# A change to a kernel

A Trainium2 kernel in raw Bass. Each change is traced through the code before it is run; then its result is given, and at the end why.

## The inputs

From the reference program:

~~~python
kernel_name = 'mk_adj_ffn_d1_adj_r2_300630'
_drawn_inputs = setup_inputs
def setup_inputs(seed: int=0):
    np.random.seed(seed)
    _w = jnp.asarray
    def _rec_inputs():
        import jax
        import jax.numpy as jnp
        _gk = jax.random.key(seed)
        x = -0.0002928 + 1 * jax.random.normal(jax.random.fold_in(_gk, 1), (64, 128, 128), jnp.float32)
        _a = jax.random.bernoulli(jax.random.fold_in(_gk, 2), 0.0625, (64, 128, 128))
        adj = _a.astype(jnp.int32)
        return (x, adj)
    x, adj = _rec_inputs()
    def _L0_gnn_setup():
        import jax, jax.numpy as jnp
        import numpy as np
        NEG_INF = -9000000000000000.0
        ALPHA = 0.2
        key = jax.random.key(seed)
        k1, k2, k3, k4 = jax.random.split(key, 4)
        B, N, Fin, Fout = (8, 1024, 128, 128)
        h = jax.random.normal(k1, (B, N, Fin), dtype=jnp.float32)
        adj = jax.random.randint(k2, (B, N, N), 0, 2, dtype=jnp.int32)
        W = jax.random.normal(k3, (Fin, Fout), dtype=jnp.float32) * 0.05
        a = jax.random.normal(k4, (2 * Fout, 1), dtype=jnp.float32) * 0.05
        return {'h': h, 'adj': adj, 'W': W, 'a': a}
    _L0_gnn_all = _L0_gnn_setup()
    _L0_gnn_in = {k: v for k, v in _L0_gnn_all.items() if k in ('W', 'a')}
    del _L0_gnn_all
    def _L0_ffn_setup():
        import jax, jax.numpy as jnp
        import numpy as np
        B, T, D, H, E = (16, 2048, 128, 256, 8)
        key = jax.random.key(seed)
        ks = jax.random.split(key, 5)
        x = jax.random.normal(ks[0], (B, T, D), dtype=jnp.float32)
        gate_w = jax.random.normal(ks[1], (D, E), dtype=jnp.float32) * 0.02
        gate_b = jnp.zeros((E,), dtype=jnp.float32)
        W1 = jax.random.normal(ks[2], (E, D, H), dtype=jnp.float32) * 0.02
        b1 = jnp.zeros((E, H), dtype=jnp.float32)
        W2 = jax.random.normal(ks[3], (E, H, D), dtype=jnp.float32) * 0.02
        b2 = jnp.zeros((E, D), dtype=jnp.float32)
        return {'x': x, 'gate_w': gate_w, 'gate_b': gate_b, 'W1': W1, 'b1': b1, 'W2': W2, 'b2': b2}
    _L0_ffn_all = _L0_ffn_setup()
    _L0_ffn_in = {k: v for k, v in _L0_ffn_all.items() if k in ('gate_w', 'gate_b', 'W1', 'b1', 'W2', 'b2')}
    del _L0_ffn_all
    return {'x': x, 'adj': adj, 'L0_gnn_W': _L0_gnn_in['W'], 'L0_gnn_a': _L0_gnn_in['a'], 'L0_ffn_gate_w': _L0_ffn_in['gate_w'], 'L0_ffn_gate_b': _L0_ffn_in['gate_b'], 'L0_ffn_W1': _L0_ffn_in['W1'], 'L0_ffn_b1': _L0_ffn_in['b1'], 'L0_ffn_W2': _L0_ffn_in['W2'], 'L0_ffn_b2': _L0_ffn_in['b2']}
def setup_inputs(seed=0):
    import zlib
    import numpy as np
    out = dict(_drawn_inputs(seed))
    spreads = {'L0_ffn_gate_b': (0.0, 0.49), 'L0_ffn_b1': (0.0, 0.8), 'L0_ffn_b2': (0.0, 0.365)}
    factors = {'L0_ffn_gate_w': 2.783, 'L0_ffn_W1': 6.515, 'L0_ffn_W2': 5.918}
    for name, (base, spread) in spreads.items():
        noise = np.random.default_rng([zlib.crc32(name.encode()), seed]).standard_normal(out[name].shape)
        drawn = base * np.exp(spread * noise) if base else spread * noise
        out[name] = jnp.asarray(drawn.astype(out[name].dtype))
    for name, factor in factors.items():
        out[name] = (out[name] * factor).astype(out[name].dtype)
    return out
~~~

## The kernel

This version passes the check below. Parts that the changes do not touch are left out, as marked.

~~~python
from contextlib import ExitStack
import concourse.bass as bass
from concourse import mybir
F32 = mybir.dt.float32
F32R = mybir.dt.float32r
BF16 = mybir.dt.bfloat16
I32 = mybir.dt.int32
ALU = mybir.AluOpType
ACT = mybir.ActivationFunctionType
AX_X = mybir.AxisListType.X
P = 128
GB = 8
E = 8
HC = 2
NC = E * (E - 1) // 2
REGION = 65 * P
NT = 64 + NC - 1
WE = P + 8 + 2 + 8
WK = P + 8 + 2
ROW = 133
SHIFT, RSTD, CWA, CWB, TOK = 128, 129, 130, 131, 132
B1 = HC * P
W2C = B1 + HC
B2C = W2C + HC * P
WCOLS = B2C + P
XR = 8
WR = 3
NO_TOKEN = 1 << 20
HALF_MASK = -(2.0 ** 52)
SLOPE = 0.2
XB = 5
WB = 3
BOUNDED = "the table holds numbers of experts, 0 to 7"
EPS = 1e-5
def build(nc, x, adj, W, a, gate_w, gate_b, W1, b1, W2, b2, out, sorted_rows):
    NG = x.shape[0] // GB
    N_GRAPHS = x.shape[0]
# ... lines 38 to 40 left out
    with ExitStack() as ctx:
        def sb(name, shape, dt=F32):
            return ctx.enter_context(nc.sbuf_tensor(name, shape, dt))
        def sem(name):
            return ctx.enter_context(nc.semaphore(name))
        wh_ps = ctx.enter_context(nc.psum_tensor("wh_ps", [P, 3, 512], F32))
        at_ps = ctx.enter_context(nc.psum_tensor("at_ps", [P, 3, 512], F32))
        q_ps = ctx.enter_context(nc.psum_tensor("q_ps", [P, 1024], F32))
# ... lines 49 to 52 left out
        earlier = sb("earlier", [P, P], BF16)
# ... lines 54 to 65 left out
        minus_half = sb("minus_half", [P, 2 * GB])
# ... lines 67 to 75 left out
        b2_raw = sb("b2_raw", [65, E, P])
        b2_part = sb("b2_part", [65, E, P], BF16)
        b2_rest = sb("b2_rest", [65, E, P])
        experts = sb("experts", [P, E, WCOLS])
# ... lines 80 to 83 left out
        bn = sb("bn", [P, 2 * GB, 6])
        stat = sb("stat", [P, 6, 2 * GB])
        minus_mean = sb("minus_mean", [P, GB, 2])
        rstd = sb("rstd", [P, 2, 2 * GB])
        bn_start = sb("bn_start", [P, 4, GB, 6])
        stat_start = sb("stat_start", [P, 5, GB])
        rstd_start = sb("rstd_start", [P, 4, GB])
        xT = sb("xT", [P, GB, P])
        wh = sb("wh", [P, WB, GB, WK + 1])
# ... lines 93 to 125 left out
        consts = sem("consts")
# ... lines 127 to 131 left out
        b2_loaded = sem("b2_loaded")
        centre_ready = sem("centre_ready")
        filled = sem("filled")
        setup_pe = sem("setup_pe")
        setup_act = sem("setup_act")
        b2_step = sem("b2_step")
        start_step = sem("start_step")
        ln_step = sem("ln_step")
        rstd_start_ready = sem("rstd_start_ready")
        rstd_ready = sem("rstd_ready")
        mask_ready = sem("mask_ready")
        xT_done = sem("xT_done")
        xT_ready = sem("xT_ready")
        wh_done = sem("wh_done")
        wh_ready = sem("wh_ready")
# ... lines 147 to 150 left out
        scores_copied = sem("scores_copied")
# ... lines 152 to 155 left out
        probsT_ready = sem("probsT_ready")
# ... lines 157 to 164 left out
        place_step = sem("place_step")
        rows_sorted = sem("rows_sorted")
# ... lines 167 to 179 left out
        o_stored = [sem(f"o_stored{k}") for k in range(XR)]
        LS = 4
        LN = 4
        RT = 20
        PL = 3
        OS = 2
        def bank(ps, g):
            return ps[:, g // 3, :], g % 3
        block = ctx.enter_context(nc.Block())
        @block.sync
        def _(sp):
            def load_x(g):
                if g >= XB:
                    sp.wait_ge(x1_ready, g - XB + 1)
                sp.dma_start(xin[:, g % XB, :, :], x_v[g]).then_inc(x_loaded[g % XB], 16)
            def load_adj(g):
                if g >= 2:
                    sp.wait_ge(mask_ready, g - 1)
                sp.dma_start(adj_sb[:, g % 2, :].rearrange("n (g m) -> n g m", g=GB), adj_v[g])\
                    .then_inc(adj_loaded[g % 2], 16)
# ... lines 200 to 207 left out
            load_adj(1)
            load_x(2)
            sp.dma_start(gb_row[:, :], gate_b.rearrange("(o e) -> o e", o=1).broadcast_to([P, E])).then_inc(gb_loaded, 16)
            sp.dma_start(experts[:, :, 0:B1], W1.rearrange("e d h -> d e h")).then_inc(experts_loaded, 16)
            w2_v = W2.rearrange("e (c p) d -> c p e d", c=HC)
            for c in range(HC):
                sp.dma_start(experts[:, :, W2C + c * P:W2C + (c + 1) * P], w2_v[c]).then_inc(experts_loaded, 16)
            b2_v = b2.rearrange("(o e) d -> o e d", o=1)
            sp.wait_ge(filled, 2)
            for k in range(3):
                sp.dma_start(b2_raw[32 * k:32 * k + 1, :, :], b2_v).then_inc(b2_loaded, 16)
            load_x(3)
            load_x(4)
            for g in range(2, NG):
                load_adj(g)
                if g + 3 < NG:
                    load_x(g + 3)
            sp.dma_start(sorted_rows.rearrange("(c r) w -> r c w", r=REGION)[0:P],
                         no_row[:, None, :].broadcast_to([P, NC, ROW])).then_inc(no_rows_stored, 16)
            sp.wait_ge(no_rows_stored, 16)
            sp.wait_ge(rows_sorted, 16 * N_GRAPHS)
            sp.wait_ge(table_ready, 1)
# ... lines 230 to 237 left out
        def _(pool):
            def rstd_of_start(g):
                pool.wait_ge(start_step, LS * g + LS)
                nc.gpsimd.tensor_tensor(rstd_start[:, g, :], stat_start[:, 4, :], minus_half[:, 0:GB], ALU.pow)\
                    .then_inc(rstd_start_ready, 1)
# ... lines 243 to 255 left out
            nc.gpsimd.affine_select(out=selector[:, :, :], in_=selector_raw[:, :, :], compare_op=ALU.not_equal,
                                    fill=1.0, base=-2 * GB, pattern=[[-1, 2 * GB], [0, P]], channel_multiplier=1)\
                .then_inc(consts, 2)
            nc.gpsimd.memset(wh[:, :, :, WK:WK + 1], 1.0)
            nc.gpsimd.memset(chosen[:, GB, :], 0.0)
            nc.gpsimd.affine_select(out=earlier[:, :], in_=ones_bf[:, 0:P], compare_op=ALU.is_gt, fill=0.0, base=0,
                                    pattern=[[1, P]], channel_multiplier=-1)
# ... lines 263 to 278 left out
            def sort_rows(first, last):
                for t in range(first, last):
                    nc.gpsimd.indirect_dma_start(
                        out=sorted_rows, out_offset=bass.IndirectOffsetOnAxis(ap=pos[:, t:t + 1], axis=0),
                        in_=rows[:, t, :], in_offset=None).then_inc(rows_sorted, 16)
            def rstd_of(i):
                w = GB if i + 4 >= NG else 2 * GB
                pool.wait_ge(ln_step, LN * i + LN)
                if i >= 2:
                    pool.wait_ge(wh_ready, min(i + 3, NG))
                nc.gpsimd.tensor_tensor(rstd[:, i % 2, 0:w], stat[:, 5, 0:w], minus_half[:, 0:w], ALU.pow)\
                    .then_inc(rstd_ready, 1)
            for g in range(1, 4):
                rstd_of_start(g)
            for i in range(NG):
                if i >= 2:
                    pool.wait_ge(place_step, PL * (i - 1))
                    sort_rows((i - 2) * GB, (i - 2) * GB + 4)
                rstd_of(i)
                if i >= 2:
                    sort_rows((i - 2) * GB + 4, (i - 1) * GB)
            for i in range(NG - 2, NG):
                pool.wait_ge(place_step, PL * (i + 1))
                sort_rows(i * GB, (i + 1) * GB)
            for n in range(NT):
                pool.wait_ge(o_step, OS * n + OS)
                nc.gpsimd.indirect_dma_start(
                    out=out_v, out_offset=bass.IndirectOffsetOnAxis(ap=xt[:, n % XR, TOK:TOK + 1].bitcast(I32), axis=0),
# ... lines 307 to 309 left out
        def _(act):
            def make_mask(g):
                act.wait_ge(adj_loaded[g % 2], 16 * (g // 2) + 16)
                if g >= 2:
                    act.wait_ge(scores_done, 2 * (g - 1))
                nc.scalar.activation(mask[:, g % 2, :], adj_sb[:, g % 2, :], ACT.Sign, bias=half_col[:, :], scale=-1.0)\
                    .then_inc(mask_ready, 1)
            def copy_xT(g, h):
                act.wait_ge(xT_done, 2 * g + h + 1)
                if g >= 1:
                    act.wait_ge(wh_done, g)
                nc.scalar.activation(xT[:, 4 * h:4 * h + 4, :].rearrange("d g n -> d (g n)"), q_ps[:, h * 512:(h + 1) * 512],
                                     ACT.Copy).then_inc(xT_ready, 1)
            def copy_wh(g):
                act.wait_ge(wh_done, g + 1)
                if g < 4:
                    act.wait_ge(rstd_start_ready, g + 1)
                    by = rstd_start[:, g, :]
                else:
                    act.wait_ge(rstd_ready, g - 3)
                    by = rstd[:, g % 2, GB:2 * GB]
                if g >= WB:
                    act.wait_ge(attn_done, 3 * (g - WB + 1))
                if g == 0:
                    act.wait_ge(consts, 14)
                for k in range(GB):
                    src, o = bank(wh_ps, k)
                    nc.scalar.activation(wh[:, g % WB, k, 0:WK], src[:, o * WE:o * WE + WK], ACT.Copy, scale=by[:, k:k + 1])
                nc.scalar.activation(x_gate[:, g * GB:g * GB + 6, :].rearrange("n (b k) e -> n b k e", b=2),
                                     wh_ps[:, 0:2, 0:3 * WE].rearrange("n b (k c) -> n b k c", k=3)[:, :, :, WK:WE], ACT.Copy)
                nc.scalar.activation(x_gate[:, g * GB + 6:g * GB + 8, :],
                                     wh_ps[:, 2, 0:2 * WE].rearrange("n (k c) -> n k c", k=2)[:, :, WK:WE], ACT.Copy)\
                    .then_inc(wh_ready, 1)
            def copy_s(g):
                act.wait_ge(s_done, g + 1)
                if g >= 1:
                    act.wait_ge(scores_done, 2 * g)
                nc.scalar.activation(s_rows[:, :], q_ps[0:32, 0:P], ACT.Copy).then_inc(s_ready, 1)
            def copy_scores(g, h):
                act.wait_ge(scores_done, 2 * g + h + 1)
                if g >= 1:
                    act.wait_ge(lrelu_ready, 2 * (g - 1) + h + 1)
                nc.scalar.activation(scores[:, h * 512:(h + 1) * 512], q_ps[:, h * 512:(h + 1) * 512], ACT.Copy)\
                    .then_inc(scores_copied, 1)
# ... lines 354 to 363 left out
            def copy_probsT(g, h):
                act.wait_ge(probsT_done, 2 * g + h + 1)
                if g >= 1 and h == 0:
                    act.wait_ge(attn_done, 3 * g)
                nc.scalar.activation(probsT[:, 4 * h:4 * h + 4, :].rearrange("m g n -> m (g n)"),
                                     q_ps[:, h * 512:(h + 1) * 512], ACT.Copy).then_inc(probsT_ready, 1)
            def exp_router(g):
                act.wait_ge(router_step, RT * g + 5)
                nc.scalar.activation(r_exp[:, :, :], logits[:, g * GB:(g + 1) * GB, :], ACT.Exp).then_inc(router_exp, 1)
            def copy_rank(g):
                act.wait_ge(rank_done, g + 1)
                if g >= 2:
                    act.wait_ge(place_step, PL * (g - 1))
                nc.scalar.activation(rank[:, g % 2, :, :].rearrange("n g c -> n (g c)"), q_ps[:, 0:(GB + 1) * NC], ACT.Copy)\
                    .then_inc(rank_ready, 1)
            act.wait_ge(setup_pe, 2)
            nc.scalar.activation(w_ext[:, 0:P], wh_ps[:, 0, 0:P], ACT.Copy)
            nc.scalar.activation(wT[:, :], wh_ps[:, 0, P:2 * P], ACT.Copy)
            nc.scalar.activation(w_ext[:, WK:WE], wh_ps[:, 0, 2 * P:2 * P + E], ACT.Copy)
# ... lines 383 to 389 left out
            copy_xT(0, 1)
            make_mask(0)
            copy_wh(0)
            copy_s(0)
            copy_scores(0, 0)
            copy_scores(0, 1)
            copy_xT(1, 0)
            copy_xT(1, 1)
            make_mask(1)
            for i in range(NG):
                if 1 <= i and i + 1 < NG:
                    copy_s(i + 1)
                exp(i)
                if 1 <= i and i + 1 < NG:
                    copy_scores(i + 1, 0)
                    copy_scores(i + 1, 1)
                copy_probsT(i, 0)
                copy_probsT(i, 1)
                if i == 0:
                    copy_wh(1)
                    copy_s(1)
                    copy_scores(1, 0)
                    copy_scores(1, 1)
                    copy_xT(2, 0)
                    copy_xT(2, 1)
                if i + 2 < NG:
                    copy_wh(i + 2)
                if i >= 2:
                    copy_rank(i - 2)
                if i >= 1:
                    exp_router(i - 1)
                if i + 3 < NG:
                    copy_xT(i + 3, 0)
                    copy_xT(i + 3, 1)
                if i + 2 < NG:
                    make_mask(i + 2)
            copy_rank(NG - 2)
            exp_router(NG - 1)
            copy_rank(NG - 1)
            act.wait_ge(table_done, 1)
            nc.scalar.activation(tile_rows[0:1, :, :].rearrange("o k n -> o (k n)"), wh_ps[0:1, 2, 0:3 * P], ACT.Copy)\
                .then_inc(table_ready, 1)
# ... lines 432 to 447 left out
            def normalise(n):
                act.wait_ge(xt_loaded[n % XR], 16 * (n // XR) + 16)
                if n >= 2:
                    act.wait_ge(xnT_done, n - 1)
                t = xt[:, n % XR, :]
                nc.scalar.activation(xn[:, n % 2, :], t[:, 0:P], ACT.Identity, bias=t[:, SHIFT:SHIFT + 1],
                                     scale=t[:, RSTD:RSTD + 1]).then_inc(xn_ready, 1)
            normalise(0)
            normalise(1)
            copy_xnT(0)
            normalise(2)
# ... lines 459 to 465 left out
        def _(dve):
            def stats_at_start(g):
                dve.wait_ge(x_loaded[g], 16)
                for k in range(GB):
                    last = nc.vector.bn_stats(bn_start[:, g, k, :], xin[:, g, k, :])
                last.then_inc(start_step, 1)
                if g >= 1:
                    dve.wait_ge(rstd_start_ready, g)
                dve.wait_ge(start_step, LS * g + 1)
                nc.vector.tensor_tensor(stat_start[:, 0, :], bn_start[:, g, :, 1], bn_start[:, g, :, 4], ALU.subtract)
                nc.vector.tensor_tensor(stat_start[:, 1, :], bn_start[:, g, :, 2], bn_start[:, g, :, 5], ALU.add)\
                    .then_inc(start_step, 1)
                dve.wait_ge(start_step, LS * g + 2)
                nc.vector.scalar_tensor_tensor(out=stat_start[:, 2, :], in0=stat_start[:, 0, :], scalar=0.25,
                                               in1=stat_start[:, 0, :], op0=ALU.mult, op1=ALU.mult)
                nc.vector.tensor_scalar(stat_start[:, 3, :], stat_start[:, 1, :], 1.0 / P, EPS, ALU.mult, ALU.add)\
                    .then_inc(start_step, 1)
                dve.wait_ge(start_step, LS * g + 3)
                nc.vector.tensor_tensor(stat_start[:, 4, :], stat_start[:, 2, :], stat_start[:, 3, :], ALU.add)\
                    .then_inc(start_step, 1)
            def split_s(g):
                dve.wait_ge(wh_ready, g + 1)
                if g >= 1:
                    dve.wait_ge(s_done, g)
                cols = wh[:, g % WB, :, P + E:P + E + 2].rearrange("n g w -> n w g")
                nc.vector.tensor_copy(s_cols[:, 0, :, :], cols).then_inc(split_step, 1)
                dve.wait_ge(split_step, 2 * g + 1)
                nc.vector.tensor_tensor(s_cols[:, 1, :, :], cols, s_cols[:, 0, :, :].bitcast(F32), ALU.subtract)\
                    .then_inc(split_step, 1)
# ... lines 495 to 501 left out
            def row_max(g, h):
                dve.wait_ge(lrelu_ready, 2 * g + h + 1)
                nc.vector.tensor_reduce(less_max[:, 4 * h:4 * h + 4],
                                        lrelu[:, h * 512:(h + 1) * 512].rearrange("n (g m) -> n g m", g=4), AX_X, ALU.max,
                                        negate=True).then_inc(max_ready, 1)
            def softmax_shift(g):
                leaky(g, 0)
                leaky(g, 1)
                row_max(g, 0)
                row_max(g, 1)
            def row_sums(g, b):
                n = 3 if b < 2 else 2
                dve.wait_ge(attn_done, 3 * g + b + 1)
                nc.vector.reciprocal(rowinv[:, 3 * b:3 * b + n],
                                     at_ps[:, b, 0:n * (WK + 1)].rearrange("n (k c) -> n k c", k=n)[:, :, WK])\
                    .then_inc(rowinv_ready, 1)
            def x1(g, k):
                if k % 3 == 0:
                    dve.wait_ge(rowinv_ready, 3 * g + k // 3 + 1)
                src, o = bank(at_ps, k)
                last = nc.vector.scalar_tensor_tensor(
                    out=rows[:, g * GB + k, 0:P], in0=src[:, o * (WK + 1):o * (WK + 1) + P],
                    scalar=rowinv[:, k:k + 1], in1=xin[:, g % XB, k, :], op0=ALU.mult, op1=ALU.add)
                if k == GB - 1:
                    last.then_inc(x1_ready, 1)
# ... lines 527 to 535 left out
            def of_x1(i, k):
                if k == 0:
                    dve.wait_ge(x1_ready, i + 1)
                last = nc.vector.bn_stats(bn[:, k, :], rows[:, i * GB + k, 0:P])
                if k == GB - 1 and i + 4 >= NG:
                    last.then_inc(ln_step, 1)
            def of_x(i, k):
# ... lines 543 to 546 left out
                if k == GB - 1:
                    last.then_inc(ln_step, 1)
            def norms(i):
                w = GB if i + 4 >= NG else 2 * GB
                if i >= 1:
                    dve.wait_ge(rstd_ready, i)
                dve.wait_ge(ln_step, LN * i + 1)
                nc.vector.tensor_tensor(stat[:, 0, 0:w], bn[:, 0:w, 1], bn[:, 0:w, 4], ALU.subtract)
                nc.vector.tensor_tensor(stat[:, 1, 0:GB], bn[:, 0:GB, 1], bn[:, 0:GB, 4], ALU.add)
                nc.vector.tensor_tensor(stat[:, 2, 0:w], bn[:, 0:w, 2], bn[:, 0:w, 5], ALU.add).then_inc(ln_step, 1)
                dve.wait_ge(ln_step, LN * i + 2)
                nc.vector.scalar_tensor_tensor(out=stat[:, 3, 0:w], in0=stat[:, 0, 0:w], scalar=0.25, in1=stat[:, 0, 0:w],
                                               op0=ALU.mult, op1=ALU.mult)
                nc.vector.tensor_scalar(minus_mean[:, :, 0], stat[:, 1, 0:GB], -0.5, None, ALU.mult)
                nc.vector.tensor_scalar(stat[:, 4, 0:w], stat[:, 2, 0:w], 1.0 / P, EPS, ALU.mult, ALU.add)\
                    .then_inc(ln_step, 1)
                dve.wait_ge(ln_step, LN * i + 3)
                nc.vector.tensor_tensor(stat[:, 5, 0:w], stat[:, 3, 0:w], stat[:, 4, 0:w], ALU.add).then_inc(ln_step, 1)
            m1, k1, total, p1, e2, p2, k2, df, qa, qb, hi, lo, tri, cls = (small[:, j, :] for j in range(14))
            kk, tt, ex = key[:, :, :], top[:, :, :], r_exp[:, :, :]
            places = place[:, None, :].broadcast_to([P, GB, E])
            def over_e(t):
                return t[:, :, None].broadcast_to([P, GB, E])
            def of(t, g):
                return t[:, g * GB:(g + 1) * GB]
            def step(g, n):
                dve.wait_ge(router_step, RT * g + n)
            def gate_sum(g):
                dve.wait_ge(rstd_ready, g + 1)
                dve.wait_ge(logits_ready, g + 1)
                by = rstd[:, g % 2, 0:GB]
                nc.vector.tensor_tensor(rows[:, g * GB:(g + 1) * GB, SHIFT:RSTD + 1], minus_mean[:, :, :],
                                        by[:, :, None].broadcast_to([P, GB, 2]), ALU.mult)
                nc.vector.tensor_tensor(of(logits, g), of(logits, g), of(x_gate, g), ALU.add).then_inc(router_step, 1)
            def gate_scale(g):
                step(g, 1)
                nc.vector.tensor_tensor(of(logits, g), of(logits, g), over_e(rstd[:, g % 2, 0:GB]), ALU.mult)\
                    .then_inc(router_step, 1)
            def gate_bias(g):
                step(g, 2)
                nc.vector.tensor_tensor(of(logits, g), of(logits, g), gb_row[:, None, :].broadcast_to([P, GB, E]), ALU.add)\
                    .then_inc(router_step, 1)
# ... lines 589 to 645 left out
            def slots(g):
                dve.wait_ge(rank_ready, g + 1)
                nc.vector.tensor_tensor(slot[:, :, :], rank[:, g % 2, 0:GB, :], chosen[:, 0:GB, :], ALU.mult)\
                    .then_inc(place_step, 1)
            def sum_slots(g):
                dve.wait_ge(place_step, PL * g + 1)
                nc.vector.tensor_reduce(pos_f[:, :], slot[:, :, :], AX_X, ALU.add).then_inc(place_step, 1)
            def store_slots(g):
                dve.wait_ge(place_step, PL * g + 2)
                nc.vector.tensor_copy(pos[:, g * GB:(g + 1) * GB], pos_f[:, :]).then_inc(place_step, 1)
            def rows_and_first(i):
                h = i - 1
                row_sums(i, 0)
                x1(i, 0)
                x1(i, 1)
                x1(i, 2)
                row_sums(i, 1)
                gate_sum(h)
                x1(i, 3)
                gate_scale(h)
                x1(i, 4)
                gate_bias(h)
                x1(i, 5)
                row_sums(i, 2)
                gate_max(h)
                x1(i, 6)
                gate_shift(h)
                x1(i, 7)
                first_keys(h)
                gates(i)
                first_place(h)
# ... lines 677 to 720 left out
            nc.vector.memset(b2_raw[:, :, :], 0.0).then_inc(filled, 1)
            dve.wait_ge(consts, 2)
            nc.vector.tensor_scalar(centre[:, :], ident[:, :], -1.0 / P, None, ALU.add).then_inc(centre_ready, 1)
            stats_at_start(0)
            dve.wait_ge(consts, 14)
            dve.wait_ge(gb_loaded, 16)
            stats_at_start(1)
            split_s(0)
            softmax_shift(0)
            for i in range(NG):
                if i == 0:
                    for b in range(3):
                        row_sums(0, b)
                        for k in range(3 * b, min(3 * b + 3, GB)):
                            x1(0, k)
                    gates(0)
                    split_s(1)
                    stats_at_start(2)
                    stats_at_start(3)
                    softmax_shift(1)
                    for k in range(GB):
                        of_x1(0, k)
                    for k in range(GB):
                        of_x(0, k)
                    norms(0)
                    split_s(2)
                else:
                    rows_and_first(i)
                    if i + 1 < NG:
                        softmax_shift(i + 1)
                    if i + 2 < NG:
                        split_s(i + 2)
                    norms_and_second(i)
                if i == 0:
                    nc.vector.memset(experts[:, :, B2C:WCOLS], 0.0).then_inc(b2_step, 1)
                    dve.wait_ge(b2_loaded, 48)
                    dve.wait_ge(b2_step, 1)
                    nc.vector.tensor_copy(b2_part[:, :, :], b2_raw[:, :, :]).then_inc(b2_step, 1)
                    dve.wait_ge(b2_step, 2)
                    nc.vector.tensor_copy(experts[0:1, :, B2C:WCOLS], b2_part[0:1, :, :])
                    nc.vector.tensor_tensor(b2_rest[:, :, :], b2_raw[:, :, :], b2_part[:, :, :], ALU.subtract)\
                        .then_inc(b2_step, 1)
                    dve.wait_ge(b2_step, 3)
                    nc.vector.tensor_copy(b2_part[:, :, :], b2_rest[:, :, :]).then_inc(b2_step, 1)
                    dve.wait_ge(b2_step, 4)
                    nc.vector.tensor_copy(experts[32:33, :, B2C:WCOLS], b2_part[32:33, :, :])
                    nc.vector.tensor_tensor(b2_raw[:, :, :], b2_rest[:, :, :], b2_part[:, :, :], ALU.subtract)\
                        .then_inc(b2_step, 1)
                    dve.wait_ge(b2_step, 5)
                    nc.vector.tensor_copy(experts[64:65, :, B2C:WCOLS], b2_raw[64:65, :, :]).then_inc(b2_step, 1)
            slots(NG - 2)
            sum_slots(NG - 2)
            store_slots(NG - 2)
            gate_sum(NG - 1)
            gate_scale(NG - 1)
            gate_bias(NG - 1)
            gate_max(NG - 1)
# ... lines 778 to 863 left out
        def _(pe):
            def keep_busy(count):
                for _ in range(count):
                    nc.tensor.matmul(q_ps[:, 0:512], ones_bf[:, 0:P], ones_bf[:, :], start=True, stop=True)
# ... lines 868 to 878 left out
            def turn_x(g):
                pe.wait_ge(x_loaded[g % XB], 16 * (g // XB) + 16)
                for h in range(2):
                    if g == 1:
                        pe.wait_ge(scores_copied, 1 + h)
                    elif g == 2:
                        pe.wait_ge(scores_copied, 3 + h)
                    elif g == 3:
                        pe.wait_ge(xT_ready, 5 + h)
                    elif g >= 4:
                        pe.wait_ge(probsT_ready, 2 * (g - 3) + 1 + h)
                        if g >= 5 and h == 0:
                            pe.wait_ge(rank_ready, g - 4)
                    for k in range(4 * h, 4 * h + 4):
                        last = nc.tensor.transpose(q_ps[:, k * P:(k + 1) * P], xin[:, g % XB, k, :], ident[:, :])
                    last.then_inc(xT_done, 1)
            def project(g):
                if g >= 1:
                    pe.wait_ge(wh_ready, g)
                else:
                    pe.wait_ge(setup_act, 3)
                for k in range(GB):
                    if k % 4 == 0:
                        pe.wait_ge(xT_ready, 2 * g + 1 + k // 4)
                    dst, o = bank(wh_ps, k)
                    last = nc.tensor.matmul(dst[:, o * WE:(o + 1) * WE], xT[:, k, :], w_ext[:, :], start=True, stop=True)
                last.then_inc(wh_done, 1)
            def score(g):
                pe.wait_ge(split_step, 2 * g + 2)
                if g == 0:
                    pe.wait_ge(consts, 6)
                if g == 0:
                    pe.wait_ge(xT_ready, 2)
                elif g == 1:
                    pe.wait_ge(probsT_ready, 2)
                elif g + 1 < NG:
                    pe.wait_ge(xT_ready, 2 * (g + 2))
                else:
                    pe.wait_ge(probsT_ready, 2 * (g - 1))
                    pe.wait_ge(rank_ready, g - 3)
                nc.tensor.transpose(q_ps[0:32, 0:P], s_cols[:, :, :, :].bitcast(F32).rearrange("n h w g -> n (h w g)"),
                                    ident[:, :]).then_inc(s_done, 1)
                pe.wait_ge(s_ready, g + 1)
                pe.wait_ge(mask_ready, g + 1)
                for h in range(2):
                    cols = slice(h * 512, (h + 1) * 512)
                    nc.tensor.matmul(q_ps[:, cols], mask_rows[:, :], ones_bf[0:32, :], start=True, stop=False)
                    nc.tensor.matmul(q_ps[:, cols], mask_diag[:, :], mask[:, g % 2, cols], start=False, stop=False)
                    nc.tensor.matmul(q_ps[:, cols], s_rows[:, :],
                                     selector[:, h * 4:(h + 1) * 4, :].rearrange("k g m -> k (g m)"), start=False, stop=False)
                    for k in range(h * 4, (h + 1) * 4):
                        last = nc.tensor.matmul(q_ps[:, k * P:(k + 1) * P], selector[:, GB + k, :], s_rows[:, :],
                                                start=False, stop=(k % 4 == 3))
                    last.then_inc(scores_done, 1)
            def attend(g):
                for h in range(2):
                    pe.wait_ge(exp_ready, 2 * g + 1 + h)
                    if g == 0:
                        pe.wait_ge(xT_ready, 3 + h)
                    else:
                        pe.wait_ge(scores_copied, 2 * min(g + 1, NG - 1) + 1 + h)
                    for k in range(4 * h, 4 * h + 4):
                        last = nc.tensor.transpose(q_ps[:, k * P:(k + 1) * P], probs[:, k, :], ident[:, :])
                    last.then_inc(probsT_done, 1)
                if g >= 1:
                    pe.wait_ge(logits_ready, g)
                for h in range(2):
                    pe.wait_ge(probsT_ready, 2 * g + 1 + h)
                    for k in range(4 * h, 4 * h + 4):
                        dst, o = bank(at_ps, k)
                        last = nc.tensor.matmul(dst[:, o * (WK + 1):(o + 1) * (WK + 1)], probsT[:, k, :], wh[:, g % WB, k, :],
                                                start=True, stop=True)
                        if k in (2, 5, 7):
                            last.then_inc(attn_done, 1)
# ... lines 953 to 964 left out
                    .then_inc(rank_done, 1)
            turn_x(0)
            project(0)
            keep_busy(8)
            score(0)
            turn_x(1)
            project(1)
            keep_busy(8)
            for i in range(NG):
                if 1 <= i and i + 1 < NG:
                    score(i + 1)
                attend(i)
                if i == 0:
                    score(1)
                    turn_x(2)
                    project(2)
                if i >= 2:
                    count_ranks(i - 2)
                if i + 3 < NG:
# ... lines 984 to 1011 left out
            def down(n, chosen_pair):
                pe.wait_ge(hid_ready, n + 1)
                if n == 0:
                    pe.wait_ge(b2_step, 6)
                    pe.wait_ge(experts_loaded, 48)
                if n >= 2:
                    pe.wait_ge(o_step, OS * (n - 1))
# ... lines 1019 to 1040 left out
_INS = ["x", "adj", "L0_gnn_W", "L0_gnn_a", "L0_ffn_gate_w", "L0_ffn_gate_b", "L0_ffn_W1", "L0_ffn_b1", "L0_ffn_W2",
        "L0_ffn_b2"]
def kernel(**inputs):
# ... lines 1044 to 1048 left out
    for name in _INS:
        v = np.ascontiguousarray(inputs[name])
        arrays[f"in_{name}"] = v
        args.append(nc.dram_tensor(f"in_{name}", v.shape, mybir.dt.from_np(v.dtype), kind="ExternalInput").ap())
    out = nc.dram_tensor("out_x", inputs["x"].shape, F32, kind="ExternalOutput").ap()
    sorted_rows = nc.dram_tensor("sorted_rows", (NC * REGION, ROW), F32, kind="Internal").ap()
# ... lines 1055 to 1058 left out
~~~

## The check

Each version is built for the chip and then run in the instruction-level simulator with its race detector on. The run must end, and the outputs must be finite and agree with the reference within bounds. A version can fail by a data race, a semaphore race, a deadlock, NaN or inf, wrong values, a read of memory that it has not written, or a refusal by the build. The simulator fills memory that was never written with NaN and refuses most reads of bytes that still belong to an earlier tile.

## Change 1, to the kernel above

~~~diff
--- before.py
+++ after.py
@@ -84,6 +84,9 @@
         bn = sb("bn", [P, 2 * GB, 6])
         stat = sb("stat", [P, 6, 2 * GB])
         minus_mean = sb("minus_mean", [P, GB, 2])
+        log_var = sb("log_var", [P, 2 * GB])
+        rough = sb("rough", [P, 2 * GB])
+        newton = sb("newton", [P, 3, 2 * GB])
         rstd = sb("rstd", [P, 2, 2 * GB])
         bn_start = sb("bn_start", [P, 4, GB, 6])
         stat_start = sb("stat_start", [P, 5, GB])
@@ -138,7 +141,9 @@
         start_step = sem("start_step")
         ln_step = sem("ln_step")
         rstd_start_ready = sem("rstd_start_ready")
-        rstd_ready = sem("rstd_ready")
+        log_ready = sem("log_ready")
+        rough_ready = sem("rough_ready")
+        rstd_step = sem("rstd_step")
         mask_ready = sem("mask_ready")
         xT_done = sem("xT_done")
         xT_ready = sem("xT_ready")
@@ -180,6 +185,7 @@
         o_stored = [sem(f"o_stored{k}") for k in range(XR)]
         LS = 4
         LN = 4
+        RS = 4
         RT = 20
         PL = 3
         OS = 2
@@ -208,20 +214,21 @@
             load_adj(1)
             load_x(2)
             sp.dma_start(gb_row[:, :], gate_b.rearrange("(o e) -> o e", o=1).broadcast_to([P, E])).then_inc(gb_loaded, 16)
+            load_x(3)
+            b2_v = b2.rearrange("(o e) d -> o e d", o=1)
+            sp.wait_ge(filled, 2)
+            for k in range(3):
+                sp.dma_start(b2_raw[32 * k:32 * k + 1, :, :], b2_v).then_inc(b2_loaded, 16)
+            load_adj(2)
+            load_x(4)
             sp.dma_start(experts[:, :, 0:B1], W1.rearrange("e d h -> d e h")).then_inc(experts_loaded, 16)
             w2_v = W2.rearrange("e (c p) d -> c p e d", c=HC)
             for c in range(HC):
                 sp.dma_start(experts[:, :, W2C + c * P:W2C + (c + 1) * P], w2_v[c]).then_inc(experts_loaded, 16)
-            b2_v = b2.rearrange("(o e) d -> o e d", o=1)
-            sp.wait_ge(filled, 2)
-            for k in range(3):
-                sp.dma_start(b2_raw[32 * k:32 * k + 1, :, :], b2_v).then_inc(b2_loaded, 16)
-            load_x(3)
-            load_x(4)
-            for g in range(2, NG):
+            for g in range(3, NG):
                 load_adj(g)
-                if g + 3 < NG:
-                    load_x(g + 3)
+                if g + 2 < NG:
+                    load_x(g + 2)
             sp.dma_start(sorted_rows.rearrange("(c r) w -> r c w", r=REGION)[0:P],
                          no_row[:, None, :].broadcast_to([P, NC, ROW])).then_inc(no_rows_stored, 16)
             sp.wait_ge(no_rows_stored, 16)
@@ -256,7 +263,6 @@
             nc.gpsimd.affine_select(out=selector[:, :, :], in_=selector_raw[:, :, :], compare_op=ALU.not_equal,
                                     fill=1.0, base=-2 * GB, pattern=[[-1, 2 * GB], [0, P]], channel_multiplier=1)\
                 .then_inc(consts, 2)
-            nc.gpsimd.memset(wh[:, :, :, WK:WK + 1], 1.0)
             nc.gpsimd.memset(chosen[:, GB, :], 0.0)
             nc.gpsimd.affine_select(out=earlier[:, :], in_=ones_bf[:, 0:P], compare_op=ALU.is_gt, fill=0.0, base=0,
                                     pattern=[[1, P]], channel_multiplier=-1)
@@ -281,25 +287,27 @@
                     nc.gpsimd.indirect_dma_start(
                         out=sorted_rows, out_offset=bass.IndirectOffsetOnAxis(ap=pos[:, t:t + 1], axis=0),
                         in_=rows[:, t, :], in_offset=None).then_inc(rows_sorted, 16)
-            def rstd_of(i):
-                w = GB if i + 4 >= NG else 2 * GB
-                pool.wait_ge(ln_step, LN * i + LN)
-                if i >= 2:
-                    pool.wait_ge(wh_ready, min(i + 3, NG))
-                nc.gpsimd.tensor_tensor(rstd[:, i % 2, 0:w], stat[:, 5, 0:w], minus_half[:, 0:w], ALU.pow)\
-                    .then_inc(rstd_ready, 1)
             for g in range(1, 4):
                 rstd_of_start(g)
-            for i in range(NG):
-                if i >= 2:
-                    pool.wait_ge(place_step, PL * (i - 1))
-                    sort_rows((i - 2) * GB, (i - 2) * GB + 4)
-                rstd_of(i)
-                if i >= 2:
-                    sort_rows((i - 2) * GB + 4, (i - 1) * GB)
-            for i in range(NG - 2, NG):
-                pool.wait_ge(place_step, PL * (i + 1))
-                sort_rows(i * GB, (i + 1) * GB)
+            nc.gpsimd.memset(experts[:, :, B2C:WCOLS], 0.0).then_inc(b2_step, 1)
+            pool.wait_ge(b2_loaded, 48)
+            pool.wait_ge(b2_step, 1)
+            nc.gpsimd.tensor_copy(b2_part[:, :, :], b2_raw[:, :, :]).then_inc(b2_step, 1)
+            pool.wait_ge(b2_step, 2)
+            nc.gpsimd.tensor_copy(experts[0:1, :, B2C:WCOLS], b2_part[0:1, :, :]).then_inc(b2_step, 1)
+            pool.wait_ge(b2_step, 3)
+            nc.gpsimd.tensor_tensor(b2_rest[:, :, :], b2_raw[:, :, :], b2_part[:, :, :], ALU.subtract).then_inc(b2_step, 1)
+            pool.wait_ge(b2_step, 4)
+            nc.gpsimd.tensor_copy(b2_part[:, :, :], b2_rest[:, :, :]).then_inc(b2_step, 1)
+            pool.wait_ge(b2_step, 5)
+            nc.gpsimd.tensor_copy(experts[32:33, :, B2C:WCOLS], b2_part[32:33, :, :]).then_inc(b2_step, 1)
+            pool.wait_ge(b2_step, 6)
+            nc.gpsimd.tensor_tensor(b2_raw[:, :, :], b2_rest[:, :, :], b2_part[:, :, :], ALU.subtract).then_inc(b2_step, 1)
+            pool.wait_ge(b2_step, 7)
+            nc.gpsimd.tensor_copy(experts[64:65, :, B2C:WCOLS], b2_raw[64:65, :, :]).then_inc(b2_step, 1)
+            for g in range(NG):
+                pool.wait_ge(place_step, PL * (g + 1))
+                sort_rows(g * GB, (g + 1) * GB)
             for n in range(NT):
                 pool.wait_ge(o_step, OS * n + OS)
                 nc.gpsimd.indirect_dma_start(
@@ -326,12 +334,10 @@
                     act.wait_ge(rstd_start_ready, g + 1)
                     by = rstd_start[:, g, :]
                 else:
-                    act.wait_ge(rstd_ready, g - 3)
+                    act.wait_ge(rstd_step, RS * (g - 4) + RS)
                     by = rstd[:, g % 2, GB:2 * GB]
                 if g >= WB:
                     act.wait_ge(attn_done, 3 * (g - WB + 1))
-                if g == 0:
-                    act.wait_ge(consts, 14)
                 for k in range(GB):
                     src, o = bank(wh_ps, k)
                     nc.scalar.activation(wh[:, g % WB, k, 0:WK], src[:, o * WE:o * WE + WK], ACT.Copy, scale=by[:, k:k + 1])
@@ -367,6 +373,12 @@
                     act.wait_ge(attn_done, 3 * g)
                 nc.scalar.activation(probsT[:, 4 * h:4 * h + 4, :].rearrange("m g n -> m (g n)"),
                                      q_ps[:, h * 512:(h + 1) * 512], ACT.Copy).then_inc(probsT_ready, 1)
+            def rough_rstd(i):
+                w = GB if i + 4 >= NG else 2 * GB
+                act.wait_ge(ln_step, LN * i + LN)
+                nc.scalar.activation(log_var[:, 0:w], stat[:, 5, 0:w], ACT.Ln).then_inc(log_ready, 1)
+                act.wait_ge(log_ready, i + 1)
+                nc.scalar.activation(rough[:, 0:w], log_var[:, 0:w], ACT.Exp, scale=-0.5).then_inc(rough_ready, 1)
             def exp_router(g):
                 act.wait_ge(router_step, RT * g + 5)
                 nc.scalar.activation(r_exp[:, :, :], logits[:, g * GB:(g + 1) * GB, :], ACT.Exp).then_inc(router_exp, 1)
@@ -390,39 +402,38 @@
             copy_xT(0, 1)
             make_mask(0)
             copy_wh(0)
+            copy_xT(1, 0)
+            copy_xT(1, 1)
             copy_s(0)
+            copy_wh(1)
             copy_scores(0, 0)
             copy_scores(0, 1)
-            copy_xT(1, 0)
-            copy_xT(1, 1)
+            copy_xT(2, 0)
+            copy_xT(2, 1)
             make_mask(1)
             for i in range(NG):
-                if 1 <= i and i + 1 < NG:
+                if i + 1 < NG:
                     copy_s(i + 1)
                 exp(i)
-                if 1 <= i and i + 1 < NG:
+                if i + 1 < NG:
                     copy_scores(i + 1, 0)
                     copy_scores(i + 1, 1)
                 copy_probsT(i, 0)
                 copy_probsT(i, 1)
-                if i == 0:
-                    copy_wh(1)
-                    copy_s(1)
-                    copy_scores(1, 0)
-                    copy_scores(1, 1)
-                    copy_xT(2, 0)
-                    copy_xT(2, 1)
+                if i >= 1:
+                    rough_rstd(i - 1)
                 if i + 2 < NG:
                     copy_wh(i + 2)
                 if i >= 2:
                     copy_rank(i - 2)
-                if i >= 1:
-                    exp_router(i - 1)
                 if i + 3 < NG:
                     copy_xT(i + 3, 0)
                     copy_xT(i + 3, 1)
+                if i >= 1:
+                    exp_router(i - 1)
                 if i + 2 < NG:
                     make_mask(i + 2)
+            rough_rstd(NG - 1)
             copy_rank(NG - 2)
             exp_router(NG - 1)
             copy_rank(NG - 1)
@@ -548,8 +559,6 @@
                     last.then_inc(ln_step, 1)
             def norms(i):
                 w = GB if i + 4 >= NG else 2 * GB
-                if i >= 1:
-                    dve.wait_ge(rstd_ready, i)
                 dve.wait_ge(ln_step, LN * i + 1)
                 nc.vector.tensor_tensor(stat[:, 0, 0:w], bn[:, 0:w, 1], bn[:, 0:w, 4], ALU.subtract)
                 nc.vector.tensor_tensor(stat[:, 1, 0:GB], bn[:, 0:GB, 1], bn[:, 0:GB, 4], ALU.add)
@@ -562,6 +571,25 @@
                     .then_inc(ln_step, 1)
                 dve.wait_ge(ln_step, LN * i + 3)
                 nc.vector.tensor_tensor(stat[:, 5, 0:w], stat[:, 3, 0:w], stat[:, 4, 0:w], ALU.add).then_inc(ln_step, 1)
+            def exact_1(i):
+                w = GB if i + 4 >= NG else 2 * GB
+                dve.wait_ge(rough_ready, i + 1)
+                nc.vector.tensor_tensor(newton[:, 0, 0:w], stat[:, 5, 0:w], rough[:, 0:w], ALU.mult).then_inc(rstd_step, 1)
+            def exact_2(i):
+                w = GB if i + 4 >= NG else 2 * GB
+                dve.wait_ge(rstd_step, RS * i + 1)
+                nc.vector.tensor_tensor(newton[:, 1, 0:w], newton[:, 0, 0:w], rough[:, 0:w], ALU.mult).then_inc(rstd_step, 1)
+            def exact_3(i):
+                w = GB if i + 4 >= NG else 2 * GB
+                dve.wait_ge(rstd_step, RS * i + 2)
+                nc.vector.tensor_scalar(newton[:, 2, 0:w], newton[:, 1, 0:w], -0.5, 1.5, ALU.mult, ALU.add)\
+                    .then_inc(rstd_step, 1)
+            def exact_4(i):
+                w = GB if i + 4 >= NG else 2 * GB
+                dve.wait_ge(rstd_step, RS * i + 3)
+                if i >= 2 and i + 2 < NG:
+                    dve.wait_ge(wh_ready, i + 3)
+                nc.vector.tensor_tensor(rstd[:, i % 2, 0:w], newton[:, 2, 0:w], rough[:, 0:w], ALU.mult).then_inc(rstd_step, 1)
             m1, k1, total, p1, e2, p2, k2, df, qa, qb, hi, lo, tri, cls = (small[:, j, :] for j in range(14))
             kk, tt, ex = key[:, :, :], top[:, :, :], r_exp[:, :, :]
             places = place[:, None, :].broadcast_to([P, GB, E])
@@ -572,7 +600,7 @@
             def step(g, n):
                 dve.wait_ge(router_step, RT * g + n)
             def gate_sum(g):
-                dve.wait_ge(rstd_ready, g + 1)
+                dve.wait_ge(rstd_step, RS * g + RS)
                 dve.wait_ge(logits_ready, g + 1)
                 by = rstd[:, g % 2, 0:GB]
                 nc.vector.tensor_tensor(rows[:, g * GB:(g + 1) * GB, SHIFT:RSTD + 1], minus_mean[:, :, :],
@@ -656,9 +684,13 @@
             def rows_and_first(i):
                 h = i - 1
                 row_sums(i, 0)
+                exact_1(h)
                 x1(i, 0)
+                exact_2(h)
                 x1(i, 1)
+                exact_3(h)
                 x1(i, 2)
+                exact_4(h)
                 row_sums(i, 1)
                 gate_sum(h)
                 x1(i, 3)
@@ -722,11 +754,17 @@
             dve.wait_ge(consts, 2)
             nc.vector.tensor_scalar(centre[:, :], ident[:, :], -1.0 / P, None, ALU.add).then_inc(centre_ready, 1)
             stats_at_start(0)
+            nc.vector.memset(wh[:, :, :, WK:WK + 1], 1.0)
+            stats_at_start(1)
+            split_s(0)
+            stats_at_start(2)
+            split_s(1)
+            for h in range(2):
+                leaky(0, h)
+                row_max(0, h)
+            stats_at_start(3)
             dve.wait_ge(consts, 14)
             dve.wait_ge(gb_loaded, 16)
-            stats_at_start(1)
-            split_s(0)
-            softmax_shift(0)
             for i in range(NG):
                 if i == 0:
                     for b in range(3):
@@ -734,43 +772,27 @@
                         for k in range(3 * b, min(3 * b + 3, GB)):
                             x1(0, k)
                     gates(0)
-                    split_s(1)
-                    stats_at_start(2)
-                    stats_at_start(3)
-                    softmax_shift(1)
+                else:
+                    rows_and_first(i)
+                if i + 1 < NG:
+                    softmax_shift(i + 1)
+                if i + 2 < NG:
+                    split_s(i + 2)
+                if i == 0:
                     for k in range(GB):
                         of_x1(0, k)
                     for k in range(GB):
                         of_x(0, k)
                     norms(0)
-                    split_s(2)
                 else:
-                    rows_and_first(i)
-                    if i + 1 < NG:
-                        softmax_shift(i + 1)
-                    if i + 2 < NG:
-                        split_s(i + 2)
                     norms_and_second(i)
-                if i == 0:
-                    nc.vector.memset(experts[:, :, B2C:WCOLS], 0.0).then_inc(b2_step, 1)
-                    dve.wait_ge(b2_loaded, 48)
-                    dve.wait_ge(b2_step, 1)
-                    nc.vector.tensor_copy(b2_part[:, :, :], b2_raw[:, :, :]).then_inc(b2_step, 1)
-                    dve.wait_ge(b2_step, 2)
-                    nc.vector.tensor_copy(experts[0:1, :, B2C:WCOLS], b2_part[0:1, :, :])
-                    nc.vector.tensor_tensor(b2_rest[:, :, :], b2_raw[:, :, :], b2_part[:, :, :], ALU.subtract)\
-                        .then_inc(b2_step, 1)
-                    dve.wait_ge(b2_step, 3)
-                    nc.vector.tensor_copy(b2_part[:, :, :], b2_rest[:, :, :]).then_inc(b2_step, 1)
-                    dve.wait_ge(b2_step, 4)
-                    nc.vector.tensor_copy(experts[32:33, :, B2C:WCOLS], b2_part[32:33, :, :])
-                    nc.vector.tensor_tensor(b2_raw[:, :, :], b2_rest[:, :, :], b2_part[:, :, :], ALU.subtract)\
-                        .then_inc(b2_step, 1)
-                    dve.wait_ge(b2_step, 5)
-                    nc.vector.tensor_copy(experts[64:65, :, B2C:WCOLS], b2_raw[64:65, :, :]).then_inc(b2_step, 1)
             slots(NG - 2)
             sum_slots(NG - 2)
             store_slots(NG - 2)
+            exact_1(NG - 1)
+            exact_2(NG - 1)
+            exact_3(NG - 1)
+            exact_4(NG - 1)
             gate_sum(NG - 1)
             gate_scale(NG - 1)
             gate_bias(NG - 1)
@@ -880,12 +902,10 @@
                 pe.wait_ge(x_loaded[g % XB], 16 * (g // XB) + 16)
                 for h in range(2):
                     if g == 1:
+                        pe.wait_ge(xT_ready, 1 + h)
+                    elif g == 2:
                         pe.wait_ge(scores_copied, 1 + h)
-                    elif g == 2:
-                        pe.wait_ge(scores_copied, 3 + h)
-                    elif g == 3:
-                        pe.wait_ge(xT_ready, 5 + h)
-                    elif g >= 4:
+                    elif g >= 3:
                         pe.wait_ge(probsT_ready, 2 * (g - 3) + 1 + h)
                         if g >= 5 and h == 0:
                             pe.wait_ge(rank_ready, g - 4)
@@ -907,11 +927,7 @@
                 pe.wait_ge(split_step, 2 * g + 2)
                 if g == 0:
                     pe.wait_ge(consts, 6)
-                if g == 0:
-                    pe.wait_ge(xT_ready, 2)
-                elif g == 1:
-                    pe.wait_ge(probsT_ready, 2)
-                elif g + 1 < NG:
+                if g + 1 < NG:
                     pe.wait_ge(xT_ready, 2 * (g + 2))
                 else:
                     pe.wait_ge(probsT_ready, 2 * (g - 1))
@@ -933,10 +949,7 @@
             def attend(g):
                 for h in range(2):
                     pe.wait_ge(exp_ready, 2 * g + 1 + h)
-                    if g == 0:
-                        pe.wait_ge(xT_ready, 3 + h)
-                    else:
-                        pe.wait_ge(scores_copied, 2 * min(g + 1, NG - 1) + 1 + h)
+                    pe.wait_ge(scores_copied, 2 * min(g + 1, NG - 1) + 1 + h)
                     for k in range(4 * h, 4 * h + 4):
                         last = nc.tensor.transpose(q_ps[:, k * P:(k + 1) * P], probs[:, k, :], ident[:, :])
                     last.then_inc(probsT_done, 1)
@@ -965,19 +978,16 @@
                     .then_inc(rank_done, 1)
             turn_x(0)
             project(0)
-            keep_busy(8)
-            score(0)
+            keep_busy(4)
             turn_x(1)
             project(1)
-            keep_busy(8)
+            score(0)
+            turn_x(2)
+            project(2)
             for i in range(NG):
-                if 1 <= i and i + 1 < NG:
+                if i + 1 < NG:
                     score(i + 1)
                 attend(i)
-                if i == 0:
-                    score(1)
-                    turn_x(2)
-                    project(2)
                 if i >= 2:
                     count_ranks(i - 2)
                 if i + 3 < NG:
@@ -1012,7 +1022,7 @@
             def down(n, chosen_pair):
                 pe.wait_ge(hid_ready, n + 1)
                 if n == 0:
-                    pe.wait_ge(b2_step, 6)
+                    pe.wait_ge(b2_step, 8)
                     pe.wait_ge(experts_loaded, 48)
                 if n >= 2:
                     pe.wait_ge(o_step, OS * (n - 1))
~~~

### Trace

**Step 1. The hunks in order.**
- New SBUF `log_var`, `rough`, `newton`: 64 + 64 + 192 = 320 bytes per partition.
- `rstd_ready` goes; `log_ready`, `rough_ready`, `rstd_step` come, with `RS = 4`.
- SP: x3, b2, adj2 and x4 load before the experts; later trips run `load_adj(g)`, `load_x(g + 2)` from g = 3.
- Pool: loses the `wh` memset and `rstd_of`, gains the b2 split with eight `b2_step` increments, and sorts one whole group at a time.
- ACT: `copy_wh` waits on `rstd_step` and loses `consts, 14`. `rough_rstd` is new. The start and loop are reordered, with `exp_router` after `copy_xT`.
- DVE: `norms` loses a wait. `exact_1` to `exact_4` are new. The `wh` memset arrives, the start is reordered and b2 is gone.
- PE: waits in `turn_x`, `score` and `attend` change, as do the start order and the count for `b2_step`.

**Step 2. The ones column of `wh`.** Column 138 is now written by DVE, with no increment of its own. Is it written before PE reads it? DVE later increments `max_ready` in `row_max(0, h)`. The passing code also lets a later DVE increment cover an earlier write, and the Trainium skill's PSUM page calls the Vector queue strict FIFO. `exp` is partly left out, but `row_sums` and the softmax need the maximum first. There is also a printed chain: ACT `copy_wh(1)` waits `rstd_start_ready >= 2`, which Pool gives after `start_step >= 8`, incremented by DVE after the memset. ACT then makes `probsT_ready`, on which `attend(0)` waits. ACT writes `0:WK`, columns 0 to 137, so the unordered writes share no byte.

**Step 3. Does anything still need `consts, 14` earlier?** DVE runs stats, `split_s`, `leaky` and `row_max` before it. The printed ones use immediates, `xin`, `wh`, `scores` and `lrelu`; `leaky` is partly left out. `gb_row` and `chosen` are first used after the wait. `make_mask(0)` already ran before the old ACT wait.

**Step 4. q_ps at the start.** `project(0)` waits `xT_ready` 1 and 2, so `keep_busy(4)` overwrites a copied bank 0. `turn_x(1)` waits 1 and 2. `score(0)` waits `xT_ready >= 4`, and ACT runs `copy_xT(1, 0..1)` before `copy_s(0)`. `turn_x(2)` waits `scores_copied` 1 and 2. `score(1)` waits `xT_ready >= 6`, met before the ACT loop. `attend(0)` waits `scores_copied` 3 and 4. `turn_x(3)` waits `probsT_ready` 1 and 2. Each bank has its reader's increment before the next writer.

**Step 5. Is there a cycle at the start?** ACT: wh0, xT1, s0, wh1, scores0, xT2, mask1. PE: turn1, project1, score0, turn2, project2. DVE: stats1, split0, stats2, split1, leaky0. `copy_wh(1)` needs `wh_done` 2, from `project(1)` ahead of `score(0)`, and `rstd_start_ready` 2, from stats1 ahead of `split_s(0)`. `split_s(1)` needs `wh_ready` 2 and `s_done` 1, both ahead of `copy_scores(0)`. `copy_xT(2)` needs `wh_done` 2. In trip 0 `score(1)` needs `split_step` 4 and `mask_ready` 2; `copy_s(1)` precedes `exp(0)`, and `copy_scores(1)` needs `lrelu_ready` 1 and 2. All advance.

**Step 6. xT and wh_ps.** `copy_xT(1)` waits `wh_done` 1, and `copy_xT(2)` waits 2. `project(2)` waits `wh_ready` 2. `copy_wh(3)` waits `attn_done` 3, so slot 0 is free.

**Step 7. SP.** `load_adj(2)` needs `mask_ready` 1, which needs adj0. b2 waits `filled` 2, one of whose increments is DVE's first memset here; the other is left out. x5 waits `mask_ready` 2 and `x1_ready` 1; it is first needed by `of_x(1)`. x7 waits `load_adj(5)`, `mask_ready` 4, given at the end of ACT trip 1, and is needed by DVE trip 3. No load waits on its own consumer.

**Step 8. The stat buffer without the wait.** Can `norms(i)` overwrite `stat[:, 5]` while ACT reads it? For i = 1, `rows_and_first(1)` runs `exact_1(0)`, which waits `rough_ready >= 1`, after the Ln read. `norms` follows in DVE order. For i = 7, `exact_1(6)` waits 7. Closed.

**Step 9. `rough` and `log_var`.** `Exp(i)` overwrites `rough` after `ln_step >= 4i + 4`, incremented in `norms(i)`, itself after `exact_4(i - 1)`. Ln to Exp waits `log_ready, i + 1`. The next Ln follows a wait on `norms(i)`, which follows `rough_ready` of the previous Exp. No overlap.

**Step 10. `rstd`.** `exact_4(2)` writes half 0, last read by `copy_wh(4)`; it waits `wh_ready >= 5`, given by that copy. i = 5 waits 8. For i = 6 and 7, w = 8 touches only `0:GB`, read by earlier DVE steps. `copy_wh(4)` waits `rstd_step >= 4`, from `exact_4(0)` in DVE trip 1; it stands in ACT trip 2. `copy_wh(7)` waits 16, from `exact_4(3)` in DVE trip 4, for ACT trip 5.

**Step 11. Trip i = 4.** ACT `rough_rstd(3)` needs `norms(3)` of DVE trip 3, whose inputs (scores 4, `wh_ready` 6, x7, router exp 2) come from ACT trip 3 or earlier. DVE `exact_1(3)` needs it in trip 4. Moving `exp_router(3)` after `copy_xT(7)` adds a wait on `turn_x(7)`: `probsT_ready` 9 and 10, `rank_ready` 3, x7. None needs the later router steps. At the end `rough_rstd(7)` waits `ln_step` 32 from trip 7; `slots(6)` before `exact_1(7)` needs `copy_rank(6)`, which does not need `exact_1(7)`.

**Step 12. The values.** The variance includes EPS, so Ln is finite. Exp of -0.5 times the log is a rough root; `1.5 - 0.5·v·y²` times y is Newton's step. Columns 0:w are all written before reading. The Trainium skill's ScalarE page puts exp and ln in one set and exp's measured error at 165 ULP, which the step squares away.

**Step 13. b2 on Pool.** SBUF only, legal partitions 0, 32 and 64. Each dependent op waits, as the cross-core warning in the skill's GPSIMD page requires. Increments total 8, matching `down`. `b2_loaded` 48 orders both the DMA and, through `filled`, DVE's memset. Columns from B2C are disjoint from the weight loads. `load_expert` is left out.

**Step 14. Sorting.** `place_step >= 3(g + 1)` precedes each group; all 64 rows are issued, so `rows_sorted` reaches 16 · 64.

**Step 15. Weighing.** No fault was found. The riskiest access is PE's read of the ones column, closed by `act.wait_ge(rstd_start_ready, g + 1)` at g = 1 and then `probsT_ready`. Residual risk lies in left-out lines. The forecast is a pass.

Verdict before the run: it passes the check (chance of passing: 84 in 100).

### Result

The version failed with a data race.

~~~text
RaceCondition: Serialization hazard (Pool instruction with Q7 core 0 reading SBUF partitions 64-79 then Pool instruction with Q7 core 4 reading SBUF partitions 64-79): the earlier instruction is Pool instruction #49 and engine Pool is only synchronized with Pool instructions through #48 when the current instruction issues; two Q7 cores both reading, or both writing, the same 16 SBUF partitions at the same time can corrupt data and hang the Pool engine (seen on trn2 hardware). Make the Pool engine wait for the earlier instruction's completion before it issues the current one.
Earlier instruction:
I-1527 :  PL TensorCopy wait:S[b2_step]>=7 out=[dt.float32@experts_set+329218:[[5136, 1], [642, 8], [1, 128]]] in=[dt.float32@b2_raw_set+65536:[[1024, 1], [1, 1024]]]  update:S[b2_step]++1
Current instruction:
I-1531 :  PL DMACopy out=[dt.float32@sorted_rows_set:[[133, 232960], [1, 133]]] in=[dt.float32@rows_set:[[8512, 128], [1, 133]], dt.int32@pos_set:[[64, 128], [1, 1]], R[Pool_last_index_1529]] queue=qPoolDynamic mode=Copy oob_is_err=True cce_op=AluOpType.bypass single_packet=False ant_dge_precooked=False  update:S[rows_sorted]+=16
~~~

## Trying a fix

Both lines belong to Pool. Instruction #49, I-1527, is the last b2 copy, `experts[64:65, :, B2C:WCOLS]` from `b2_raw[64:65, :, :]`: it waits `b2_step` 7 and gives 8. Cores are counted from the operand's start partition, so core 0 reads partitions 64-79. The current I-1531 is an indirect DMA of `sort_rows`, which reads `rows` and `pos` over 128 partitions, with core 4 on 64-79. Only `place_step` is waited for between them. It is DVE's and says nothing of that copy, so Pool is synchronized only through #48. The change set it off by moving the split to Pool and leaving its last line without a wait. The other b2 lines each wait for the one before. A repair can wait for count 8 on Pool before the group loop; one wait there serves every sort.

~~~diff
--- before.py
+++ after.py
@@ -306,4 +306,5 @@
             pool.wait_ge(b2_step, 7)
             nc.gpsimd.tensor_copy(experts[64:65, :, B2C:WCOLS], b2_raw[64:65, :, :]).then_inc(b2_step, 1)
+            pool.wait_ge(b2_step, 8)
             for g in range(NG):
                 pool.wait_ge(place_step, PL * (g + 1))
~~~

The eight Pool instructions of the split bring `b2_step` to exactly 8, the last by the copy in the message, so the new wait holds the first sort until that copy has completed. It needs nothing from a later instruction, so it adds no cycle, and `down` still waits for the same 8. No memory or semaphore is added. The remaining risk is a second fault behind the first, most likely in left-out lines that read `experts` or use the new order. Chance of passing: 87 in 100.

The patched version passed the check.

The run confirms the cause and the forecast: with `pool.wait_ge(b2_step, 8)` the version passed the check, and no second fault showed; the patched version was not run on a chip. The patch cures the fault, since Pool itself now waits for the copy's completion. It gives up only the overlap of that copy with the first row sort. The change's own plan stands whole, and the printed lines show no other place to mend.

## Why change 1 failed

The rule comes from the message: two Q7 cores must not both read, or both write, the same 16 partitions at once, even where the operands share no bytes. Before the change the copies that start at partitions 32 and 64 ran on DVE, and the printed Pool operands of `rstd_of` start at partition 0, which gives the same core map as the DMA. The message says that the overlap can corrupt data and hang the engine on trn2, so a chip would be exposed too. Whether the long wait for row places usually hides it was not run.

The trace in hindsight. Step 13 is where the trace went wrong: "Each dependent op waits, as the cross-core warning in the skill's GPSIMD page requires." That sentence is true of the data dependences inside the b2 chain, but it is not enough. For the chain's end the step noted only that the increments match the count in `down`, which is a wait of PE and not of Pool. It never set the last copy beside its next Pool neighbour.

Step 14 looked only at `place_step` for row readiness and at the total of `rows_sorted`. Step 15 was therefore false in finding no fault, in naming PE's read of the ones column as the riskiest access, and in placing the residual risk in left-out lines. The gap stood in printed lines.

The copy at partition 32 shows what was missing: the next Pool instruction after it stands behind a Pool wait for its completion, `pool.wait_ge(b2_step, 6)`.

Step 7 also left out that x7 waits for `x1_ready` 3; this does no harm.

To carry over. When work whose operands start at a partition other than 0 moves to Pool, check each such instruction against every Pool instruction before or after it from which no wait of Pool for the earlier one's completion separates it, an indirect DMA included, even if they share no bytes. If the start partitions differ and the same 16 partitions are read by both or written by both, Pool itself must wait for the earlier one's completion.
